# A change to a kernel

A Trainium2 kernel in raw Bass. Each change is traced through the code before it is run; then its result is given, and at the end why.

## The inputs

The reference program's inputs, by name, type and shape:

~~~text
x: float32 [4, 512, 128]
ctx_1024: float32 [4, 32, 128]
L0_attn_Wq: float32 [128, 128]
L0_attn_Wk: float32 [128, 128]
L0_attn_Wv: float32 [128, 128]
L0_attn_Wo: float32 [128, 128]
L0_attn_bo: float32 [128]
L0_xattn_Wq: float32 [128, 1024]
L0_xattn_bq: float32 [1024]
L0_xattn_Wk: float32 [128, 1024]
L0_xattn_bk: float32 [1024]
L0_xattn_Wv: float32 [128, 1024]
L0_xattn_bv: float32 [1024]
L0_xattn_Wo: float32 [1024, 128]
L0_xattn_bo: float32 [128]
L0_ffn_router_w: float32 [128, 8]
L0_ffn_gate_proj: float32 [8, 128, 352]
L0_ffn_up_proj: float32 [8, 128, 352]
L0_ffn_down_proj: float32 [8, 352, 128]
~~~

## The kernel

This version passes the check below. Parts that the changes do not touch are left out, as marked.

~~~python
from contextlib import ExitStack
import concourse.bass as bass
from concourse import mybir
F32 = mybir.dt.float32
BF16 = mybir.dt.bfloat16
F16 = mybir.dt.float16
I32 = mybir.dt.int32
ALU = mybir.AluOpType
ACT = mybir.ActivationFunctionType
AX = mybir.AxisListType
P = 128
B, T, D = 4, 512, 128
NTOK = B * T
NT = NTOK // P
TPB = T // P
H1, DH = 16, 8
H2, DX, M = 16, 64, 32
HM = H2 * M
BM = B * M
NPAIR = H2 // 2
KT4 = HM // P
E, F = 8, 352
NF = -(-F // P)
FP = NF * P
TOPK = 2
NPK = TOPK * NT
NSLOT = TOPK * NTOK // P + E - 1
UNR = 3
NIT = NSLOT // UNR
EPS_Z = 1e-6
EPS_LN = 1e-5
BIG = 1e30
assert NIT * UNR == NSLOT
C_ID = 0
C_TRI = C_ID + P
C_BLK = C_TRI + P
C_SEG = C_BLK + P
C_REV = C_SEG + P
C_IOTA = C_REV + P
C_ONES = C_IOTA + P
C_J128 = C_ONES + P
C_TOK = C_J128 + NSLOT
C_DUMMY = C_TOK + NPK
C_HALF = C_DUMMY + NSLOT
C_EPS = C_HALF + 16
C_NEG = C_EPS + 1
NCONST = C_NEG + 1
B_ID, B_STRICT, B_ONE, B_MASK = 0, P, 2 * P, 3 * P
NCONSTB = B_MASK + HM
SEMS = """ld_x ld_w1 ld_const ld_constb ld_ctx ld_wkv ld_wq ld_bias ld_wo2 ld_gu ld_dn ld_bo1
 kt_ps vt_ps kt_sb vt_sb g_ps g_sb c_ps c_hi c_r1 c_mid c_r2 c_split csT_ps csT_sb crow_zero crow_ld
 vwt_ps vwt_sb vw_ps vw_sb xb_ready
 qkv_ps er_ready v_ready feat kc_ready kq_ready den_ready z_ready kv_ready u0_ps u1_ps qu_ready intra_ready
# ... lines 54 to 58 left out
def decoder_layer(nc, xn, xT, wqkv, wo1, bo1, consts, constb, ctxT, wk, wv, wqT, biases, wo2, router,
                  wgu, wdn, out):
    x2_dram = nc.dram_tensor("x2_rows", (NTOK, D), F32, kind="Internal").ap()
    y_dram = nc.dram_tensor("expert_rows", (TOPK * NTOK + NSLOT * P, D), F32, kind="Internal").ap()
    with ExitStack() as ctx:
        def sb(name, shape, dt=F32):
            return ctx.enter_context(nc.sbuf_tensor(name, shape, dt))
        S = {n: ctx.enter_context(nc.semaphore(n)) for n in SEMS}
        xt_loaded = [ctx.enter_context(nc.semaphore(f"xt_loaded{c}")) for c in range(TPB)]
        x2_stored = [ctx.enter_context(nc.semaphore(f"x2_stored{c}")) for c in range(TPB)]
        y_ld = [ctx.enter_context(nc.semaphore(f"y_ld{g}")) for g in range(4)]
        xg_loaded = [ctx.enter_context(nc.semaphore(f"xg_loaded{c}")) for c in range(UNR)]
        y_scattered = [ctx.enter_context(nc.semaphore(f"y_scattered{c}")) for c in range(UNR)]
        c32 = sb("c32", [P, NCONST])
        cb = sb("cb", [P, NCONSTB], BF16)
        wqkv_sb = sb("wqkv_sb", [P, 3 * D])
        wo1_sb = sb("wo1_sb", [P, D])
        bo1_sb = sb("bo1_sb", [P, D])
        router_sb = sb("router_sb", [P, E])
        wgu_sb = sb("wgu_sb", [P, E * 2 * FP])
        wdn_sb = sb("wdn_sb", [P, E * NF * D])
        ident, tri = c32[:, C_ID:C_ID + P], c32[:, C_TRI:C_TRI + P]
        blockmask, segment = c32[:, C_BLK:C_BLK + P], c32[:, C_SEG:C_SEG + P]
        identb, strictb, onesb = cb[:, B_ID:B_ID + P], cb[:, B_STRICT:B_STRICT + P], cb[:, B_ONE:B_ONE + P]
        causalb = cb[:, B_MASK:B_MASK + HM]
        ctx_sb = sb("ctx_sb", [P, BM])
        early = sb("early", [P, 8 * H2 * DX])
        part = lambda k, n=1: early[:, k * H2 * DX:(k + n) * H2 * DX]
        wk_sb, wv_sb = part(0), part(1)
        wq_sb = part(2).rearrange("p (q d) -> p q d", q=NPAIR)
        wo2_sb = part(3).rearrange("p (q d) -> p q d", q=NPAIR)
        kT = part(4).rearrange("p (q m) -> p q m", q=NPAIR)
        vT = part(5).rearrange("p (q m) -> p q m", q=NPAIR)
        vwT = part(6, 2).rearrange("p (b m) -> p b m", b=B)
        yk = part(0, 4).rearrange("p (k n d) -> p k n d", k=TOPK, d=D)
        z = part(4, 2).rearrange("p (n d) -> p n d", d=D)
        zn = part(6, 2).rearrange("p (n d) -> p n d", d=D)
        bias_sb = sb("bias_sb", [P, 3 * NPAIR + 1])
        G = sb("G", [P, B, HM])
        VW = sb("VW", [P, B, KT4 * D])
        c_r = sb("c_r", [P, 2, H2])
        c_parts = sb("c_parts", [P, 3, H2], BF16)
        c_partsT = sb("c_partsT", [H2, 3, BM], BF16)
        crow = sb("crow", [P, B, HM], BF16)
        x_all = sb("x_all", [P, NT, D])
        xb_all = sb("xb_all", [P, NT, D])
        xT_sb = sb("xT_sb", [P, TPB, P])
# ... lines 106 to 112 left out
        Z = sb("Z", [P, H1])
# ... lines 114 to 184 left out
        ps = [ctx.enter_context(nc.psum_tensor(f"bank{i}", [P, 512], F32)) for i in range(8)]
        block = ctx.enter_context(nc.Block())
        def tile_steps(eng, step, lag):
            for c in range(TPB):
                step(0, c)
            with eng.Fori(1, B) as b:
                for c in range(TPB):
                    step(b, c)
            for c in range(lag):
                step(B, c)
        def on(b, c, lag):
            return not isinstance(b, int) or 0 <= TPB * b + c - lag < NT
        def cnt_of(b, c, lag):
            return TPB * b + (c - lag + 1)
        def carries(b, c, lag):
            k = c - lag
            return 3 * (b + k // TPB) + k % TPB
        def wait(eng, sem, v):
            if not isinstance(v, int) or v > 0:
                eng.wait_ge(sem, v)
        @block.sync
        def _(sp):
            sp.dma_start(xT_sb[:, 0, :], xT[:, 0:P]).then_inc(xt_loaded[0], 16)
            sp.dma_start(wqkv_sb[:], wqkv).then_inc(S["ld_w1"], 16)
            sp.dma_start(ctx_sb[:], ctxT).then_inc(S["ld_ctx"], 16)
            sp.dma_start(wk_sb, wk).then_inc(S["ld_wkv"], 16)
            sp.dma_start(wv_sb, wv).then_inc(S["ld_wkv"], 16)
            sp.dma_start(bias_sb[:], biases).then_inc(S["ld_bias"], 16)
            sp.dma_start(c32[:], consts).then_inc(S["ld_const"], 16)
            sp.dma_start(wq_sb, wqT).then_inc(S["ld_wq"], 16)
            sp.dma_start(wo2_sb, wo2).then_inc(S["ld_wo2"], 16)
            sp.dma_start(cb[:], constb).then_inc(S["ld_constb"], 16)
            sp.dma_start(x_all[:], xn.rearrange("(n p) d -> p n d", p=P)).then_inc(S["ld_x"], 16)
            sp.dma_start(bo1_sb[:], bo1.partition_broadcast(P)).then_inc(S["ld_bo1"], 16)
            sp.dma_start(wo1_sb[:], wo1).then_inc(S["ld_w1"], 16)
            sp.dma_start(router_sb[:], router).then_inc(S["ld_w1"], 16)
            for c in range(1, TPB):
                sp.dma_start(xT_sb[:, c, :], xT[:, c * P:(c + 1) * P]).then_inc(xt_loaded[c], 16)
            sp.wait_ge(S["csT_sb"], 1)
            sp.wait_ge(S["crow_zero"], 1)
            for k in range(3):
                for b in range(B):
                    sp.dma_start(crow[k:k + 1, b, :].rearrange("o (h m) -> o h m", m=M),
                                 c_partsT[:, k, b * M:(b + 1) * M]).then_inc(S["crow_ld"], 16)
            sp.dma_start(wgu_sb[:], wgu).then_inc(S["ld_gu"], 16)
            sp.dma_start(wdn_sb[:], wdn).then_inc(S["ld_dn"], 16)
            def step(b, c):
                if not isinstance(b, int) or b < B - 1:
                    sp.wait_ge(S["qkv_ps"], cnt_of(b, c, 0))
                    sp.dma_start(xT_sb[:, c, :], xT[:, bass.ds((b + 1) * T + c * P, P)]).then_inc(xt_loaded[c], 16)
                if on(b, c, 4):
                    sp.wait_ge(S["x2_ready"], cnt_of(b, c, 4))
                    sp.dma_start(x2_dram[bass.ds((b - 1) * T + c * P, P), :],
                                 x2_ring[:, c, :]).then_inc(x2_stored[c], 16)
            for c in range(TPB):
                step(0, c)
            with sp.Fori(1, B - 1) as b:
                for c in range(TPB):
                    step(b, c)
            for b in (B - 1, B):
                for c in range(TPB):
                    step(b, c)
            for c in range(TPB):
                sp.wait_ge(x2_stored[c], 16 * (B + 1))
            sp.dma_start(x2_all[:], x2_dram.rearrange("(n p) d -> p n d", p=P)).then_inc(S["x2_ld"], 16)
            for k in range(UNR):
                sp.wait_ge(y_scattered[k], 16 * NIT)
            yv = y_dram[0:TOPK * NTOK, :].rearrange("(k n p) d -> p k n d", p=P, k=TOPK)
            for g in range(4):
                for k in range(TOPK):
                    sp.dma_start(yk[:, k, 4 * g:4 * g + 4, :], yv[:, k, 4 * g:4 * g + 4, :]).then_inc(y_ld[g], 16)
            ov = out.rearrange("(n p) d -> p n d", p=P)
            for g in range(4):
                sp.wait_ge(S["zn_ready"], g + 1)
                sp.dma_start(ov[:, 4 * g:4 * g + 4, :], zn[:, 4 * g:4 * g + 4, :]).then_inc(S["out_st"], 16)
            sp.wait_ge(S["out_st"], 64)
        @block.tensor
        def _(pe):
            mm = nc.tensor.matmul
            pe.wait_ge(S["ld_ctx"], 16)
            pe.wait_ge(S["ld_wkv"], 32)
            for w, bank, done in ((wk_sb, 0, "kt_ps"), (wv_sb, 2, "vt_ps")):
                for q in range(NPAIR):
                    last = mm(ps[bank + q // 4][:, (q % 4) * BM:(q % 4 + 1) * BM], w[:, q * P:(q + 1) * P],
                              ctx_sb[:], start=True, stop=True)
                last.then_inc(S[done], 1)
            pe.wait_ge(S["kt_sb"], 1)
            pe.wait_ge(S["ld_wq"], 16)
            for h in range(H2):
                r = slice(DX * (h // NPAIR), DX * (h // NPAIR) + DX)
                last = mm(ps[4 + h // 4][:, (h % 4) * BM:(h % 4 + 1) * BM], wq_sb[r, h % NPAIR, :], kT[r, h % NPAIR, :],
                          start=True, stop=True)
                if h % 4 == 3:
                    last.then_inc(S["g_ps"], 1)
            for h in range(H2):
                r = slice(DX * (h // NPAIR), DX * (h // NPAIR) + DX)
                last = mm(ps[h // NPAIR][:, h % NPAIR:h % NPAIR + 1], kT[r, h % NPAIR, :],
                          bias_sb[r, 2 * NPAIR + h % NPAIR:2 * NPAIR + h % NPAIR + 1],
                          start=True, stop=True)
            last.then_inc(S["c_ps"], 1)
            pe.wait_ge(S["vt_sb"], 1)
            pe.wait_ge(S["ld_wo2"], 16)
            for h in range(H2):
                r = slice(DX * (h // NPAIR), DX * (h // NPAIR) + DX)
                if h % 4 == 0:
                    pe.wait_ge(S["g_sb"], h // 4 + 1)
                last = mm(ps[4 + h // 4][:, (h % 4) * BM:(h % 4 + 1) * BM], wo2_sb[r, h % NPAIR, :], vT[r, h % NPAIR, :],
                          start=True, stop=True)
                if h % 4 == 3:
                    last.then_inc(S["vwt_ps"], 1)
            pe.wait_ge(S["c_split"], 1)
            pe.wait_ge(S["ld_constb"], 16)
            for k in range(3):
                last = nc.tensor.transpose(ps[2].bitcast(BF16)[0:H2, k * BM:(k + 1) * BM], c_parts[:, k, :], identb)
            last.then_inc(S["csT_ps"], 1)
            pe.wait_ge(S["vwt_sb"], 4)
            pe.wait_ge(S["ld_const"], 16)
            for b in range(B):
                for k in range(KT4):
                    last = nc.tensor.transpose(ps[4 + b][:, k * D:(k + 1) * D], vwT[:, b, k * P:(k + 1) * P], ident)
                last.then_inc(S["vw_ps"], 1)
            def step(b, c):
                n = lambda lag: cnt_of(b, c, lag)
                carried = c > 0
                batch = lambda lag: b + (c - lag) // TPB
                row = lambda t, bb: t[:, bb, :] if isinstance(bb, int) else t[:, bass.ds(bb, 1), :]
                if on(b, c, 0):
                    pe.wait_ge(xt_loaded[c], 16 * (b + 1))
                    mm(ps[0][:, 0:3 * D], xT_sb[:, c, :], wqkv_sb[:], start=True, stop=True).then_inc(S["qkv_ps"], 1)
                if on(b, c, 2):
                    pe.wait_ge(S["x1_ready"], n(2))
                    nc.tensor.transpose(ps[4][:, 2 * P:3 * P], x1[:, (c - 2) % TPB, :], ident).then_inc(S["x1t_ps"], 1)
                if on(b, c, 3):
                    pe.wait_ge(S["pn_ready"], n(3))
# ... lines 319 to 322 left out
                    last.then_inc(S["pt_ps"], 1)
                if on(b, c, 2):
                    pe.wait_ge(S["x1t_sb"], n(2))
                    bb = batch(2)
                    first = (c - 2) % TPB == 0
                    mm(ps[5][:], x1T[:], row(G, bb), start=True, stop=False)
                    last = mm(ps[5][:], onesb, row(crow, bb), start=False, stop=not first)
# ... lines 330 to 351 left out
                if on(b, c, 0) and carried:
                    pe.wait_ge(S["feat"], n(0))
                    pe.wait_ge(S["v_ready"], n(0))
                    nc.tensor.transpose(ps[0][:, 0:P], qk[:, c % 2, 0:D], ident).then_inc(S["qt_ps"], 1)
                if on(b, c, 4):
                    pe.wait_ge(S["x2t_sb"], n(4))
                    mm(ps[4][:, P:P + E], x2T[:], router_sb[:], start=True, stop=True).then_inc(S["rt_ps"], 1)
                def running_sum(k):
                    mm(ps[1 + k][:], tri, kv[:, c % 2, k * 512:(k + 1) * 512], start=True,
                       stop=True).then_inc(S[f"u{k}_ps"], 1)
                if on(b, c, 0):
                    pe.wait_ge(S["kv_ready"], n(0))
                    running_sum(0)
                if on(b, c, 0):
                    running_sum(1)
                if on(b, c, 0) and carried:
                    pe.wait_ge(S["qt_sb"], carries(b, c, 0))
                    wait(pe, S["y1_ready"], n(1))
                    mm(ps[7][:, 2 * P:2 * P + D], qT[:], sblk[:], start=True, stop=True).then_inc(S["inter_ps"], 1)
                if on(b, c, 0) and c < TPB - 1:
                    if not carried:
                        wait(pe, S["sblk_ready"], carries(b, c, 0))
                    mm(ps[3][:, 0:D], qk[:, c % 2, D:2 * D], vn[:, c % 2, :], start=c == 0, stop=True,
                       skip_group_check=True).then_inc(S["s_ps"], 1)
            pe.wait_ge(S["crow_ld"], 3 * B * 16)
            pe.wait_ge(S["vw_sb"], 4)
            pe.wait_ge(S["ld_w1"], 48)
            tile_steps(pe, step, 4)
            pe.wait_ge(S["onehot_ready"], 1)
            hb = hotb[:].rearrange("p n e -> p (n e)")
            mm(ps[0][:, 0:P], strictb, hb, start=True, stop=True)
            mm(ps[0][:, P:2 * P], onesb, hb, start=True, stop=True).then_inc(S["rank_ps"], 1)
            for i in range(NPK):
                if i % 8 == 0:
# ... lines 386 to 429 left out
        @block.scalar
        def _(ac):
            act_f = nc.scalar.activation
            for g in range(4):
                ac.wait_ge(S["g_ps"], g + 1)
                act_f(G[:, :, g * P:(g + 1) * P].rearrange("p b (h m) -> p h b m", m=M),
                      ps[4 + g][:].rearrange("p (h b m) -> p h b m", b=B, m=M), ACT.Copy).then_inc(S["g_sb"], 1)
            ac.wait_ge(S["csT_ps"], 1)
            act_f(c_partsT[:].rearrange("p k m -> p (k m)"), ps[2].bitcast(BF16)[0:H2, 0:3 * BM], ACT.Copy).then_inc(S["csT_sb"], 1)
            for b in range(B):
                ac.wait_ge(S["vw_ps"], b + 1)
                act_f(VW[:, b, :], ps[4 + b][:], ACT.Copy).then_inc(S["vw_sb"], 1)
            def step(b, c):
                n = lambda lag: cnt_of(b, c, lag)
                if on(b, c, 0):
                    s2 = c % 2
                    ac.wait_ge(S["qkv_ps"], n(0))
                    act_f(ex[:, s2, :], ps[0][:, 0:2 * D], ACT.Exp)
                    act_f(rl[:, s2, :], ps[0][:, 0:2 * D], ACT.Relu).then_inc(S["er_ready"], 1)
                if on(b, c, 2):
                    ac.wait_ge(S["x1t_ps"], n(2))
                    act_f(x1T[:], ps[4][:, 2 * P:3 * P], ACT.Copy).then_inc(S["x1t_sb"], 1)
                if on(b, c, 0):
                    act_f(vn[:, c % 2, :], ps[0][:, 2 * D:3 * D], ACT.Copy).then_inc(S["v_ready"], 1)
                if on(b, c, 3):
                    ac.wait_ge(S["pt_ps"], n(3))
                    act_f(pT[:], ps[6][:], ACT.Copy).then_inc(S["pt_sb"], 1)
                if on(b, c, 4):
                    ac.wait_ge(S["nb2_ready"], n(4))
                    ac.wait_ge(x2_stored[c], 16 * b)
                    act_f(x2_ring[:, c, :], y2[:, c % 2, :], ACT.Identity, bias=nb2[:, c % 2:c % 2 + 1],
                          scale=rs2[:, c % 2:c % 2 + 1]).then_inc(S["x2_ready"], 1)
                if on(b, c, 1):
                    ac.wait_ge(S["outT_ps"], n(1))
                    act_f(oT[:], ps[7][:, 0:P], ACT.Copy).then_inc(S["oT_sb"], 1)
                if on(b, c, 4):
                    ac.wait_ge(S["x2t_ps"], n(4))
                    act_f(x2T[:], ps[4][:, 0:P], ACT.Copy).then_inc(S["x2t_sb"], 1)
                if on(b, c, 0) and c > 0:
                    ac.wait_ge(S["qt_ps"], carries(b, c, 0))
                    act_f(qT[:], ps[0][:, 0:P], ACT.Copy).then_inc(S["qt_sb"], 1)
                if on(b, c, 2):
                    ac.wait_ge(S["sd_ready"], n(2))
                    act_f(pr[:, c % 2, :], pr[:, c % 2, :], ACT.Exp, scale=float(DX) ** -0.5).then_inc(S["exp_ready"], 1)
                if on(b, c, 1):
                    s2 = (c - 1) % 2
                    ac.wait_ge(S["nb1_ready"], n(1))
                    act_f(x1[:, (c - 1) % TPB, :], y1[:, s2, :], ACT.Identity, bias=nb1[:, s2:s2 + 1],
                          scale=rs1[:, s2:s2 + 1]).then_inc(S["x1_ready"], 1)
            tile_steps(ac, step, 4)
            ac.wait_ge(S["dl_ready"], 1)
            act_f(e2[:], dl[:], ACT.Exp).then_inc(S["e2_ready"], 1)
            ac.wait_ge(S["idx_ready"], 1)
            ac.wait_ge(S["ld_gu"], 16)
            def estep(i, u):
                has = lambda lag: not isinstance(i, int) or 0 <= UNR * i + u - lag < NSLOT
                n = lambda lag: UNR * i + (u - lag + 1)
# ... lines 487 to 506 left out
        def _(pool):
            g = nc.gpsimd
            g.memset(crow[:], 0.0).then_inc(S["crow_zero"], 1)
            pool.wait_ge(S["ld_x"], 16)
            pool.wait_ge(S["ld_bo1"], 16)
            g.tensor_tensor(xb_all[:], x_all[:], bo1_sb[:].unsqueeze(1).broadcast_to([P, NT, D]),
                            ALU.add).then_inc(S["xb_ready"], 1)
            pool.wait_ge(S["ld_const"], 16)
            half = c32[:, C_HALF:C_HALF + 1]
            eps = c32[:, C_EPS:C_EPS + 1]
            neg1 = c32[:, C_NEG:C_NEG + 1]
            def normaliser(k, mv, rs, nb, s2, n):
                pool.wait_ge(S[f"var{k}_ready"], n)
                g.tensor_tensor(negm[:, k - 1:k], mv[:, s2, 0:1], neg1, ALU.mult)
                g.tensor_tensor(ve[:, k - 1:k], mv[:, s2, 1:2], eps, ALU.add).then_inc(S[f"ve{k}_ready"], 1)
                pool.wait_ge(S[f"ve{k}_ready"], n)
                g.tensor_tensor(rs[:, s2:s2 + 1], ve[:, k - 1:k], half, ALU.pow).then_inc(S[f"rs{k}_ready"], 1)
                pool.wait_ge(S[f"rs{k}_ready"], n)
                g.tensor_tensor(nb[:, s2:s2 + 1], rs[:, s2:s2 + 1], negm[:, k - 1:k],
                                ALU.mult).then_inc(S[f"nb{k}_ready"], 1)
            def step(b, c):
                n = lambda lag: cnt_of(b, c, lag)
                if on(b, c, 0):
                    s2 = c % 2
                    pool.wait_ge(S["feat"], n(0))
                    pool.wait_ge(S["v_ready"], n(0))
                    g.tensor_tensor(kv[:, s2, :].rearrange("p (d h e) -> p d h e", d=DH, e=DH),
                                    qk[:, s2, D:2 * D].rearrange("p (d h) -> p d h", d=DH).unsqueeze(3)
                                    .broadcast_to([P, DH, H1, DH]),
                                    vn[:, s2, :].rearrange("p (h e) -> p h e", e=DH).unsqueeze(1)
                                    .broadcast_to([P, DH, H1, DH]), ALU.mult).then_inc(S["kv_ready"], 1)
                if on(b, c, 1):
                    normaliser(1, mv1, rs1, nb1, (c - 1) % 2, n(1))
                if on(b, c, 2):
                    s2 = (c - 2) % 2
                    pool.wait_ge(S["rsm_ready"], n(2))
                    g.tensor_tensor(pn[:, s2, :].rearrange("p (h m) -> p h m", m=M),
                                    pr[:, s2, :].rearrange("p (h m) -> p h m", m=M),
                                    rsm[:, s2, :].unsqueeze(2).broadcast_to([P, H2, M]), ALU.mult).then_inc(S["pn_ready"], 1)
                if on(b, c, 3):
                    normaliser(2, mv2, rs2, nb2, (c - 3) % 2, n(3))
# ... lines 548 to 563 left out
            for q in range(4):
                pool.wait_ge(S["z_var"], q + 1)
                sl = slice(4 * q, 4 * q + 4)
                g.tensor_tensor(vez[:, sl], mvz[:, sl, 1], eps.broadcast_to([P, 4]), ALU.add).then_inc(S["z_ve"], 1)
                pool.wait_ge(S["z_ve"], q + 1)
                g.tensor_tensor(rsz[:, sl], vez[:, sl], c32[:, C_HALF:C_HALF + 4], ALU.pow).then_inc(S["z_rs"], 1)
        @block.vector
        def _(dv):
            v = nc.vector
            TT, TS, STT = v.tensor_tensor, v.tensor_scalar, v.scalar_tensor_tensor
            dv.wait_ge(S["ld_bias"], 16)
            for t, bank, col, src, done in ((kT, 0, 0, "kt_ps", "kt_sb"), (vT, 2, NPAIR, "vt_ps", "vt_sb")):
                dv.wait_ge(S[src], 1)
                for k in range(2):
                    last = TT(t[:, 4 * k:4 * k + 4, :], ps[bank + k][:].rearrange("p (q m) -> p q m", q=4),
                              bias_sb[:, col + 4 * k:col + 4 * k + 4].unsqueeze(2).broadcast_to([P, 4, BM]), ALU.add)
                last.then_inc(S[done], 1)
            dv.wait_ge(S["c_ps"], 1)
            for g in range(2):
                hs = slice(g * NPAIR, g * NPAIR + NPAIR)
                last = v.tensor_copy(c_parts[:, 0, hs], ps[g][:, 0:NPAIR])
            last.then_inc(S["c_hi"], 1)
            dv.wait_ge(S["c_hi"], 1)
            for g in range(2):
                hs = slice(g * NPAIR, g * NPAIR + NPAIR)
                last = TT(c_r[:, 0, hs], ps[g][:, 0:NPAIR], c_parts[:, 0, hs], ALU.subtract)
            last.then_inc(S["c_r1"], 1)
            dv.wait_ge(S["c_r1"], 1)
            v.tensor_copy(c_parts[:, 1, :], c_r[:, 0, :]).then_inc(S["c_mid"], 1)
            dv.wait_ge(S["c_mid"], 1)
            TT(c_r[:, 1, :], c_r[:, 0, :], c_parts[:, 1, :], ALU.subtract).then_inc(S["c_r2"], 1)
            dv.wait_ge(S["c_r2"], 1)
            v.tensor_copy(c_parts[:, 2, :], c_r[:, 1, :]).then_inc(S["c_split"], 1)
            for k in range(4):
                dv.wait_ge(S["vwt_ps"], k + 1)
                src = ps[4 + k][:].rearrange("p (h b m) -> p h b m", b=B, m=M)
                dst = vwT[:, :, k * P:(k + 1) * P].rearrange("p b (h m) -> p h b m", m=M)
                if k == 0:
                    TS(dst[:, 0], src[:, 0], bias_sb[:, 3 * NPAIR:3 * NPAIR + 1], None, ALU.add)
                    v.tensor_copy(dst[:, 1:4], src[:, 1:4]).then_inc(S["vwt_sb"], 1)
                else:
                    v.tensor_copy(dst, src).then_inc(S["vwt_sb"], 1)
            dv.wait_ge(S["xb_ready"], 1)
            dv.wait_ge(S["ld_const"], 16)
            for c in range(TPB):
                dv.sem_inc(x2_stored[c], 16)
            v.memset(kcq[:, D:D + H1], EPS_Z)
            def step(b, c):
# ... lines 612 to 623 left out
                if on(b, c, 1) and (c - 1) % TPB:
                    dv.wait_ge(S["intra_ready"], n(1))
                    dv.wait_ge(S["inter_ps"], carries(b, c, 1))
                    TT(osum[:], ps[7][:, 2 * P:2 * P + D], intra[:], ALU.add).then_inc(S["comb_ready"], 1)
                if on(b, c, 0):
                    dv.wait_ge(S["feat"], n(0))
                    v.tensor_tensor_scan(kcum[:], segment, qk[:, c % 2, D:2 * D], 0.0,
                                         ALU.mult, ALU.add).then_inc(S["kc_ready"], 1)
                if on(b, c, 1):
                    o3 = on_t[:].rearrange("p (h e) -> p h e", e=DH)
# ... lines 634 to 652 left out
                if on(b, c, 2):
                    s2 = (c - 2) % 2
                    dv.wait_ge(S["max_ready"], n(2))
                    TT(pr[:, s2, :].rearrange("p (h m) -> p h m", m=M), s3,
                       mx[:].unsqueeze(2).broadcast_to([P, H2, M]), ALU.subtract).then_inc(S["sd_ready"], 1)
                if on(b, c, 0):
                    dv.wait_ge(S["den_ready"], n(0))
                    v.reciprocal(Z[:], den[:]).then_inc(S["z_ready"], 1)
                if on(b, c, 1):
                    dv.wait_ge(S["wo_ps"], n(1))
                    TT(y1[:, (c - 1) % 2, :].unsqueeze(1), ps[7][:, P:P + D].unsqueeze(1), tile(xb_all, 1),
                       ALU.add).then_inc(S["y1_ready"], 1)
                if on(b, c, 3):
                    dv.wait_ge(S["pv_ps"], n(3))
                    TT(y2[:, (c - 3) % 2, :], ps[6][:, 0:D], x1[:, (c - 3) % TPB, :], ALU.add).then_inc(S["y2_ready"], 1)
                if on(b, c, 1):
                    dv.wait_ge(S["y1_ready"], n(1))
# ... lines 670 to 682 left out
                if on(b, c, 2):
                    s2 = (c - 2) % 2
                    dv.wait_ge(S["exp_ready"], n(2))
                    v.tensor_reduce(sm[:], pr[:, s2, :].rearrange("p (h m) -> p h m", m=M), AX.X, ALU.add).then_inc(S["sum_ready"], 1)
                if on(b, c, 3):
                    v.bn_aggr(mv2[:, (c - 3) % 2, :], st[:, 1, :]).then_inc(S["var2_ready"], 1)
                if on(b, c, 2):
                    dv.wait_ge(S["sum_ready"], n(2))
                    v.reciprocal(rsm[:, (c - 2) % 2, :], sm[:]).then_inc(S["rsm_ready"], 1)
                def q_times_sum(k):
                    dv.wait_ge(S[f"u{k}_ps"], n(0))
                    return TT(qu[:, 512 * k:512 * k + 512].rearrange("p (a e) -> p a e", e=DH),
                              ps[1 + k][:].rearrange("p (a e) -> p a e", e=DH),
                              qk[:, c % 2, 64 * k:64 * k + 64].unsqueeze(2).broadcast_to([P, 64, DH]), ALU.mult)
# ... lines 697 to 701 left out
            count = [0]
            def then(ins):
                count[0] += 1
                ins.then_inc(S["route"], 1)
                dv.wait_ge(S["route"], count[0])
            dv.wait_ge(S["logits_ready"], NT)
            rev = c32[:, C_REV:C_REV + P].rearrange("p (n e) -> p n e", e=E)
            lane = lambda t: t.unsqueeze(2).broadcast_to([P, NT, E])
            for k in range(TOPK):
                src = logits if k == 0 else l2nd
# ... lines 712 to 784 left out
            def norm_group(q):
                dv.wait_ge(S["z_rs"], q + 1)
                for t in range(4 * q, 4 * q + 4):
                    last = TS(zn[:, t, :], z[:, t, :], mvz[:, t, 0:1], rsz[:, t:t + 1], ALU.subtract, ALU.mult)
                last.then_inc(S["zn_ready"], 1)
# ... lines 790 to 801 left out
def layout(inputs):
# ... lines 803 to 806 left out
    wqkv = np.concatenate([dh(a["L0_attn_Wq"]), dh(a["L0_attn_Wk"]), a["L0_attn_Wv"]], axis=1)
    pairs = lambda w: w.reshape(-1, 2, NPAIR, DX).transpose(0, 2, 1, 3).reshape(-1, H2 * DX)
    two = lambda v: pairs(v).reshape(NPAIR, P).T
    biases = np.concatenate([two(a["L0_xattn_bk"]), two(a["L0_xattn_bv"]), two(a["L0_xattn_bq"]),
                             a["L0_xattn_bo"].reshape(D, 1)], axis=1)
    dn = a["L0_ffn_down_proj"]
    wdn = np.zeros((E, FP, D), dn.dtype)
# ... lines 814 to 834 left out
    cb = np.zeros((P, NCONSTB), np.float32)
# ... lines 836 to 847 left out
def kernel(**inputs):
# ... lines 849 to 853 left out
    for name, value in layout(inputs).items():
        value = np.ascontiguousarray(value)
        arrays[f"in_{name}"] = value
        args.append(nc.dram_tensor(f"in_{name}", value.shape, mybir.dt.from_np(value.dtype), kind="ExternalInput").ap())
    out = nc.dram_tensor("out_rows", (NTOK, D), F32, kind="ExternalOutput").ap()
# ... lines 859 to 862 left out
~~~

## The check

Each version is built for the chip and then run in the instruction-level simulator with its race detector on. The run must end, and the outputs must be finite and agree with the reference within bounds. A version can fail by a data race, a semaphore race, a deadlock, NaN or inf, wrong values, a read of memory that it has not written, or a refusal by the build. The simulator fills memory that was never written with NaN and refuses most reads of bytes that still belong to an earlier tile.

## Change 1, to the kernel above

~~~diff
--- before.py
+++ after.py
@@ -45,9 +45,10 @@
 C_EPS = C_HALF + 16
 C_NEG = C_EPS + 1
 NCONST = C_NEG + 1
+VWT_BANK = (1, 2, 6, 1)
 B_ID, B_STRICT, B_ONE, B_MASK = 0, P, 2 * P, 3 * P
 NCONSTB = B_MASK + HM
-SEMS = """ld_x ld_w1 ld_const ld_constb ld_ctx ld_wkv ld_wq ld_bias ld_wo2 ld_gu ld_dn ld_bo1
+SEMS = """ld_x ld_wqkv ld_w1 ld_const ld_tables ld_constb ld_ctx ld_wkv ld_wq ld_bias ld_wo2 ld_gu ld_dn ld_bo1
  kt_ps vt_ps kt_sb vt_sb g_ps g_sb c_ps c_hi c_r1 c_mid c_r2 c_split csT_ps csT_sb crow_zero crow_ld
  vwt_ps vwt_sb vw_ps vw_sb xb_ready
  qkv_ps er_ready v_ready feat kc_ready kq_ready den_ready z_ready kv_ready u0_ps u1_ps qu_ready intra_ready
@@ -93,7 +94,7 @@
         yk = part(0, 4).rearrange("p (k n d) -> p k n d", k=TOPK, d=D)
         z = part(4, 2).rearrange("p (n d) -> p n d", d=D)
         zn = part(6, 2).rearrange("p (n d) -> p n d", d=D)
-        bias_sb = sb("bias_sb", [P, 3 * NPAIR + 1])
+        bias_sb = sb("bias_sb", [P, 2 * NPAIR + H2 + 1])
         G = sb("G", [P, B, HM])
         VW = sb("VW", [P, B, KT4 * D])
         c_r = sb("c_r", [P, 2, H2])
@@ -204,22 +205,26 @@
                 eng.wait_ge(sem, v)
         @block.sync
         def _(sp):
+            x_rows = xn.rearrange("(n p) d -> p n d", p=P)
             sp.dma_start(xT_sb[:, 0, :], xT[:, 0:P]).then_inc(xt_loaded[0], 16)
-            sp.dma_start(wqkv_sb[:], wqkv).then_inc(S["ld_w1"], 16)
+            sp.dma_start(wqkv_sb[:], wqkv).then_inc(S["ld_wqkv"], 16)
+            sp.dma_start(c32[:, 0:C_REV], consts[:, 0:C_REV]).then_inc(S["ld_const"], 16)
             sp.dma_start(ctx_sb[:], ctxT).then_inc(S["ld_ctx"], 16)
             sp.dma_start(wk_sb, wk).then_inc(S["ld_wkv"], 16)
+            sp.dma_start(bias_sb[:], biases).then_inc(S["ld_bias"], 16)
             sp.dma_start(wv_sb, wv).then_inc(S["ld_wkv"], 16)
-            sp.dma_start(bias_sb[:], biases).then_inc(S["ld_bias"], 16)
-            sp.dma_start(c32[:], consts).then_inc(S["ld_const"], 16)
-            sp.dma_start(wq_sb, wqT).then_inc(S["ld_wq"], 16)
-            sp.dma_start(wo2_sb, wo2).then_inc(S["ld_wo2"], 16)
-            sp.dma_start(cb[:], constb).then_inc(S["ld_constb"], 16)
-            sp.dma_start(x_all[:], xn.rearrange("(n p) d -> p n d", p=P)).then_inc(S["ld_x"], 16)
+            sp.dma_start(xT_sb[:, 1, :], xT[:, P:2 * P]).then_inc(xt_loaded[1], 16)
+            sp.dma_start(x_all[:, 0:TPB, :], x_rows[:, 0:TPB, :]).then_inc(S["ld_x"], 16)
             sp.dma_start(bo1_sb[:], bo1.partition_broadcast(P)).then_inc(S["ld_bo1"], 16)
             sp.dma_start(wo1_sb[:], wo1).then_inc(S["ld_w1"], 16)
+            sp.dma_start(wq_sb, wqT).then_inc(S["ld_wq"], 16)
+            sp.dma_start(cb[:], constb).then_inc(S["ld_constb"], 16)
+            sp.dma_start(c32[:, C_REV:NCONST], consts[:, C_REV:NCONST]).then_inc(S["ld_tables"], 16)
+            sp.dma_start(wo2_sb, wo2).then_inc(S["ld_wo2"], 16)
+            for c in range(2, TPB):
+                sp.dma_start(xT_sb[:, c, :], xT[:, c * P:(c + 1) * P]).then_inc(xt_loaded[c], 16)
             sp.dma_start(router_sb[:], router).then_inc(S["ld_w1"], 16)
-            for c in range(1, TPB):
-                sp.dma_start(xT_sb[:, c, :], xT[:, c * P:(c + 1) * P]).then_inc(xt_loaded[c], 16)
+            sp.dma_start(x_all[:, TPB:, :], x_rows[:, TPB:, :]).then_inc(S["ld_x"], 16)
             sp.wait_ge(S["csT_sb"], 1)
             sp.wait_ge(S["crow_zero"], 1)
             for k in range(3):
@@ -261,54 +266,68 @@
         @block.tensor
         def _(pe):
             mm = nc.tensor.matmul
-            pe.wait_ge(S["ld_ctx"], 16)
-            pe.wait_ge(S["ld_wkv"], 32)
-            for w, bank, done in ((wk_sb, 0, "kt_ps"), (wv_sb, 2, "vt_ps")):
-                for q in range(NPAIR):
-                    last = mm(ps[bank + q // 4][:, (q % 4) * BM:(q % 4 + 1) * BM], w[:, q * P:(q + 1) * P],
-                              ctx_sb[:], start=True, stop=True)
-                last.then_inc(S[done], 1)
-            pe.wait_ge(S["kt_sb"], 1)
-            pe.wait_ge(S["ld_wq"], 16)
-            for h in range(H2):
-                r = slice(DX * (h // NPAIR), DX * (h // NPAIR) + DX)
-                last = mm(ps[4 + h // 4][:, (h % 4) * BM:(h % 4 + 1) * BM], wq_sb[r, h % NPAIR, :], kT[r, h % NPAIR, :],
-                          start=True, stop=True)
-                if h % 4 == 3:
-                    last.then_inc(S["g_ps"], 1)
-            for h in range(H2):
-                r = slice(DX * (h // NPAIR), DX * (h // NPAIR) + DX)
-                last = mm(ps[h // NPAIR][:, h % NPAIR:h % NPAIR + 1], kT[r, h % NPAIR, :],
-                          bias_sb[r, 2 * NPAIR + h % NPAIR:2 * NPAIR + h % NPAIR + 1],
-                          start=True, stop=True)
-            last.then_inc(S["c_ps"], 1)
-            pe.wait_ge(S["vt_sb"], 1)
-            pe.wait_ge(S["ld_wo2"], 16)
-            for h in range(H2):
-                r = slice(DX * (h // NPAIR), DX * (h // NPAIR) + DX)
-                if h % 4 == 0:
-                    pe.wait_ge(S["g_sb"], h // 4 + 1)
-                last = mm(ps[4 + h // 4][:, (h % 4) * BM:(h % 4 + 1) * BM], wo2_sb[r, h % NPAIR, :], vT[r, h % NPAIR, :],
-                          start=True, stop=True)
-                if h % 4 == 3:
-                    last.then_inc(S["vwt_ps"], 1)
-            pe.wait_ge(S["c_split"], 1)
-            pe.wait_ge(S["ld_constb"], 16)
-            for k in range(3):
-                last = nc.tensor.transpose(ps[2].bitcast(BF16)[0:H2, k * BM:(k + 1) * BM], c_parts[:, k, :], identb)
-            last.then_inc(S["csT_ps"], 1)
-            pe.wait_ge(S["vwt_sb"], 4)
-            pe.wait_ge(S["ld_const"], 16)
-            for b in range(B):
-                for k in range(KT4):
-                    last = nc.tensor.transpose(ps[4 + b][:, k * D:(k + 1) * D], vwT[:, b, k * P:(k + 1) * P], ident)
-                last.then_inc(S["vw_ps"], 1)
+            def context_stage(k):
+                if k == 0:
+                    pe.wait_ge(S["ld_ctx"], 16)
+                    for w, bank, done in ((wk_sb, 4, "kt_ps"), (wv_sb, 6, "vt_ps")):
+                        pe.wait_ge(S["ld_wkv"], 16 if bank == 4 else 32)
+                        for q in range(NPAIR):
+                            last = mm(ps[bank + q // 4][:, (q % 4) * BM:(q % 4 + 1) * BM], w[:, q * P:(q + 1) * P],
+                                      ctx_sb[:], start=True, stop=True)
+                        last.then_inc(S[done], 1)
+                if k == 1:
+                    pe.wait_ge(S["kt_sb"], 1)
+                    pe.wait_ge(S["vt_sb"], 1)
+                    for q in range(NPAIR):
+                        last = mm(ps[6][:, 2 * q:2 * q + 2], kT[:, q, :],
+                                  bias_sb[:, 2 * NPAIR + 2 * q:2 * NPAIR + 2 * q + 2], start=True, stop=True)
+                    last.then_inc(S["c_ps"], 1)
+                    pe.wait_ge(S["ld_wq"], 16)
+                    for h in range(H2):
+                        if h % 4 == 0 and h // 4 >= 2:
+                            pe.wait_ge(S["g_sb"], h // 4 - 1)
+                        r = slice(DX * (h // NPAIR), DX * (h // NPAIR) + DX)
+                        last = mm(ps[4 + h // 4 % 2][:, (h % 4) * BM:(h % 4 + 1) * BM], wq_sb[r, h % NPAIR, :],
+                                  kT[r, h % NPAIR, :], start=True, stop=True)
+                        if h % 4 == 3:
+                            last.then_inc(S["g_ps"], 1)
+                    pe.wait_ge(S["c_split"], 1)
+                    pe.wait_ge(S["ld_constb"], 16)
+                    for t in range(3):
+                        last = nc.tensor.transpose(ps[6].bitcast(BF16)[0:H2, t * BM:(t + 1) * BM], c_parts[:, t, :], identb)
+                    last.then_inc(S["csT_ps"], 1)
+                if k == 2:
+                    pe.wait_ge(S["ld_wo2"], 16)
+                    pe.wait_ge(S["csT_sb"], 1)
+                    for h in range(H2):
+                        if h == 3 * 4:
+                            pe.wait_ge(S["vwt_sb"], 1)
+                        r = slice(DX * (h // NPAIR), DX * (h // NPAIR) + DX)
+                        last = mm(ps[VWT_BANK[h // 4]][:, (h % 4) * BM:(h % 4 + 1) * BM], wo2_sb[r, h % NPAIR, :],
+                                  vT[r, h % NPAIR, :], start=True, stop=True)
+                        if h % 4 == 3:
+                            last.then_inc(S["vwt_ps"], 1)
+                    pe.wait_ge(S["vwt_sb"], 4)
+                if k == 3:
+                    for b in range(B):
+                        if b >= 2:
+                            pe.wait_ge(S["vw_sb"], b - 1)
+                        for t in range(KT4):
+                            last = nc.tensor.transpose(ps[4 + 2 * (b % 2)][:, t * D:(t + 1) * D],
+                                                       vwT[:, b, t * P:(t + 1) * P], ident)
+                        last.then_inc(S["vw_ps"], 1)
+                    pe.wait_ge(S["vw_sb"], 4)
             def step(b, c):
                 n = lambda lag: cnt_of(b, c, lag)
                 carried = c > 0
                 batch = lambda lag: b + (c - lag) // TPB
                 row = lambda t, bb: t[:, bb, :] if isinstance(bb, int) else t[:, bass.ds(bb, 1), :]
-                if on(b, c, 0):
+                first_batch = isinstance(b, int) and b == 0
+                if on(b, c, 0):
+                    if first_batch and c == 0:
+                        pe.wait_ge(S["ld_wqkv"], 16)
+                    if first_batch and c == 1:
+                        pe.wait_ge(S["ld_w1"], 16)
                     pe.wait_ge(xt_loaded[c], 16 * (b + 1))
                     mm(ps[0][:, 0:3 * D], xT_sb[:, c, :], wqkv_sb[:], start=True, stop=True).then_inc(S["qkv_ps"], 1)
                 if on(b, c, 2):
@@ -323,6 +342,9 @@
                     last.then_inc(S["pt_ps"], 1)
                 if on(b, c, 2):
                     pe.wait_ge(S["x1t_sb"], n(2))
+                    if first_batch and c == 2:
+                        pe.wait_ge(S["g_sb"], 4)
+                        pe.wait_ge(S["crow_ld"], 3 * B * 16)
                     bb = batch(2)
                     first = (c - 2) % TPB == 0
                     mm(ps[5][:], x1T[:], row(G, bb), start=True, stop=False)
@@ -359,6 +381,9 @@
                 def running_sum(k):
                     mm(ps[1 + k][:], tri, kv[:, c % 2, k * 512:(k + 1) * 512], start=True,
                        stop=True).then_inc(S[f"u{k}_ps"], 1)
+                if first_batch and c < 3:
+                    context_stage(c)
+                    pe.wait_ge(S["ld_const"], 16)
                 if on(b, c, 0):
                     pe.wait_ge(S["kv_ready"], n(0))
                     running_sum(0)
@@ -373,9 +398,10 @@
                         wait(pe, S["sblk_ready"], carries(b, c, 0))
                     mm(ps[3][:, 0:D], qk[:, c % 2, D:2 * D], vn[:, c % 2, :], start=c == 0, stop=True,
                        skip_group_check=True).then_inc(S["s_ps"], 1)
-            pe.wait_ge(S["crow_ld"], 3 * B * 16)
-            pe.wait_ge(S["vw_sb"], 4)
-            pe.wait_ge(S["ld_w1"], 48)
+                if first_batch and c == 2:
+                    context_stage(3)
+                if first_batch and c == 3:
+                    pe.wait_ge(S["ld_w1"], 32)
             tile_steps(pe, step, 4)
             pe.wait_ge(S["onehot_ready"], 1)
             hb = hotb[:].rearrange("p n e -> p (n e)")
@@ -430,15 +456,19 @@
         @block.scalar
         def _(ac):
             act_f = nc.scalar.activation
-            for g in range(4):
-                ac.wait_ge(S["g_ps"], g + 1)
-                act_f(G[:, :, g * P:(g + 1) * P].rearrange("p b (h m) -> p h b m", m=M),
-                      ps[4 + g][:].rearrange("p (h b m) -> p h b m", b=B, m=M), ACT.Copy).then_inc(S["g_sb"], 1)
-            ac.wait_ge(S["csT_ps"], 1)
-            act_f(c_partsT[:].rearrange("p k m -> p (k m)"), ps[2].bitcast(BF16)[0:H2, 0:3 * BM], ACT.Copy).then_inc(S["csT_sb"], 1)
-            for b in range(B):
-                ac.wait_ge(S["vw_ps"], b + 1)
-                act_f(VW[:, b, :], ps[4 + b][:], ACT.Copy).then_inc(S["vw_sb"], 1)
+            def context_stage(k):
+                if k == 1:
+                    for g in range(4):
+                        ac.wait_ge(S["g_ps"], g + 1)
+                        act_f(G[:, :, g * P:(g + 1) * P].rearrange("p b (h m) -> p h b m", m=M),
+                              ps[4 + g % 2][:].rearrange("p (h b m) -> p h b m", b=B, m=M), ACT.Copy).then_inc(S["g_sb"], 1)
+                    ac.wait_ge(S["csT_ps"], 1)
+                    act_f(c_partsT[:].rearrange("p k m -> p (k m)"), ps[6].bitcast(BF16)[0:H2, 0:3 * BM],
+                          ACT.Copy).then_inc(S["csT_sb"], 1)
+                if k == 3:
+                    for b in range(B):
+                        ac.wait_ge(S["vw_ps"], b + 1)
+                        act_f(VW[:, b, :], ps[4 + 2 * (b % 2)][:], ACT.Copy).then_inc(S["vw_sb"], 1)
             def step(b, c):
                 n = lambda lag: cnt_of(b, c, lag)
                 if on(b, c, 0):
@@ -468,6 +498,8 @@
                 if on(b, c, 0) and c > 0:
                     ac.wait_ge(S["qt_ps"], carries(b, c, 0))
                     act_f(qT[:], ps[0][:, 0:P], ACT.Copy).then_inc(S["qt_sb"], 1)
+                if isinstance(b, int) and b == 0 and c == 1:
+                    context_stage(1)
                 if on(b, c, 2):
                     ac.wait_ge(S["sd_ready"], n(2))
                     act_f(pr[:, c % 2, :], pr[:, c % 2, :], ACT.Exp, scale=float(DX) ** -0.5).then_inc(S["exp_ready"], 1)
@@ -476,6 +508,8 @@
                     ac.wait_ge(S["nb1_ready"], n(1))
                     act_f(x1[:, (c - 1) % TPB, :], y1[:, s2, :], ACT.Identity, bias=nb1[:, s2:s2 + 1],
                           scale=rs1[:, s2:s2 + 1]).then_inc(S["x1_ready"], 1)
+                if isinstance(b, int) and b == 0 and c == 2:
+                    context_stage(3)
             tile_steps(ac, step, 4)
             ac.wait_ge(S["dl_ready"], 1)
             act_f(e2[:], dl[:], ACT.Exp).then_inc(S["e2_ready"], 1)
@@ -507,11 +541,11 @@
         def _(pool):
             g = nc.gpsimd
             g.memset(crow[:], 0.0).then_inc(S["crow_zero"], 1)
-            pool.wait_ge(S["ld_x"], 16)
-            pool.wait_ge(S["ld_bo1"], 16)
-            g.tensor_tensor(xb_all[:], x_all[:], bo1_sb[:].unsqueeze(1).broadcast_to([P, NT, D]),
-                            ALU.add).then_inc(S["xb_ready"], 1)
-            pool.wait_ge(S["ld_const"], 16)
+            def first_residual(k, lo, hi):
+                pool.wait_ge(S["ld_x"], 16 * (k + 1))
+                pool.wait_ge(S["ld_bo1"], 16)
+                g.tensor_tensor(xb_all[:, lo:hi, :], x_all[:, lo:hi, :], bo1_sb[:].unsqueeze(1).broadcast_to([P, hi - lo, D]),
+                                ALU.add).then_inc(S["xb_ready"], 1)
             half = c32[:, C_HALF:C_HALF + 1]
             eps = c32[:, C_EPS:C_EPS + 1]
             neg1 = c32[:, C_NEG:C_NEG + 1]
@@ -535,6 +569,12 @@
                                     .broadcast_to([P, DH, H1, DH]),
                                     vn[:, s2, :].rearrange("p (h e) -> p h e", e=DH).unsqueeze(1)
                                     .broadcast_to([P, DH, H1, DH]), ALU.mult).then_inc(S["kv_ready"], 1)
+                if isinstance(b, int) and b == 0 and c == 0:
+                    first_residual(0, 0, TPB)
+                if isinstance(b, int) and b == 0 and c == 1:
+                    pool.wait_ge(S["ld_tables"], 16)
+                if isinstance(b, int) and b == 0 and c == 2:
+                    first_residual(1, TPB, NT)
                 if on(b, c, 1):
                     normaliser(1, mv1, rs1, nb1, (c - 1) % 2, n(1))
                 if on(b, c, 2):
@@ -571,40 +611,38 @@
         def _(dv):
             v = nc.vector
             TT, TS, STT = v.tensor_tensor, v.tensor_scalar, v.scalar_tensor_tensor
-            dv.wait_ge(S["ld_bias"], 16)
-            for t, bank, col, src, done in ((kT, 0, 0, "kt_ps", "kt_sb"), (vT, 2, NPAIR, "vt_ps", "vt_sb")):
-                dv.wait_ge(S[src], 1)
-                for k in range(2):
-                    last = TT(t[:, 4 * k:4 * k + 4, :], ps[bank + k][:].rearrange("p (q m) -> p q m", q=4),
-                              bias_sb[:, col + 4 * k:col + 4 * k + 4].unsqueeze(2).broadcast_to([P, 4, BM]), ALU.add)
-                last.then_inc(S[done], 1)
-            dv.wait_ge(S["c_ps"], 1)
-            for g in range(2):
-                hs = slice(g * NPAIR, g * NPAIR + NPAIR)
-                last = v.tensor_copy(c_parts[:, 0, hs], ps[g][:, 0:NPAIR])
-            last.then_inc(S["c_hi"], 1)
-            dv.wait_ge(S["c_hi"], 1)
-            for g in range(2):
-                hs = slice(g * NPAIR, g * NPAIR + NPAIR)
-                last = TT(c_r[:, 0, hs], ps[g][:, 0:NPAIR], c_parts[:, 0, hs], ALU.subtract)
-            last.then_inc(S["c_r1"], 1)
-            dv.wait_ge(S["c_r1"], 1)
-            v.tensor_copy(c_parts[:, 1, :], c_r[:, 0, :]).then_inc(S["c_mid"], 1)
-            dv.wait_ge(S["c_mid"], 1)
-            TT(c_r[:, 1, :], c_r[:, 0, :], c_parts[:, 1, :], ALU.subtract).then_inc(S["c_r2"], 1)
-            dv.wait_ge(S["c_r2"], 1)
-            v.tensor_copy(c_parts[:, 2, :], c_r[:, 1, :]).then_inc(S["c_split"], 1)
-            for k in range(4):
-                dv.wait_ge(S["vwt_ps"], k + 1)
-                src = ps[4 + k][:].rearrange("p (h b m) -> p h b m", b=B, m=M)
-                dst = vwT[:, :, k * P:(k + 1) * P].rearrange("p b (h m) -> p h b m", m=M)
+            def context_stage(k):
                 if k == 0:
-                    TS(dst[:, 0], src[:, 0], bias_sb[:, 3 * NPAIR:3 * NPAIR + 1], None, ALU.add)
-                    v.tensor_copy(dst[:, 1:4], src[:, 1:4]).then_inc(S["vwt_sb"], 1)
-                else:
-                    v.tensor_copy(dst, src).then_inc(S["vwt_sb"], 1)
-            dv.wait_ge(S["xb_ready"], 1)
-            dv.wait_ge(S["ld_const"], 16)
+                    dv.wait_ge(S["ld_bias"], 16)
+                    for t, bank, col, src, done in ((kT, 4, 0, "kt_ps", "kt_sb"), (vT, 6, NPAIR, "vt_ps", "vt_sb")):
+                        dv.wait_ge(S[src], 1)
+                        for i in range(2):
+                            last = TT(t[:, 4 * i:4 * i + 4, :], ps[bank + i][:].rearrange("p (q m) -> p q m", q=4),
+                                      bias_sb[:, col + 4 * i:col + 4 * i + 4].unsqueeze(2).broadcast_to([P, 4, BM]), ALU.add)
+                        last.then_inc(S[done], 1)
+                if k == 1:
+                    dv.wait_ge(S["c_ps"], 1)
+                    c_all = ps[6][:, 0:H2].rearrange("p (q t) -> p t q", t=2)
+                    heads = lambda t: t.rearrange("p (t q) -> p t q", t=2)
+                    v.tensor_copy(heads(c_parts[:, 0, :]), c_all).then_inc(S["c_hi"], 1)
+                    dv.wait_ge(S["c_hi"], 1)
+                    TT(heads(c_r[:, 0, :]), c_all, heads(c_parts[:, 0, :]), ALU.subtract).then_inc(S["c_r1"], 1)
+                    dv.wait_ge(S["c_r1"], 1)
+                    v.tensor_copy(c_parts[:, 1, :], c_r[:, 0, :]).then_inc(S["c_mid"], 1)
+                    dv.wait_ge(S["c_mid"], 1)
+                    TT(c_r[:, 1, :], c_r[:, 0, :], c_parts[:, 1, :], ALU.subtract).then_inc(S["c_r2"], 1)
+                    dv.wait_ge(S["c_r2"], 1)
+                    v.tensor_copy(c_parts[:, 2, :], c_r[:, 1, :]).then_inc(S["c_split"], 1)
+                if k == 2:
+                    for i in range(4):
+                        dv.wait_ge(S["vwt_ps"], i + 1)
+                        src = ps[VWT_BANK[i]][:].rearrange("p (h b m) -> p h b m", b=B, m=M)
+                        dst = vwT[:, :, i * P:(i + 1) * P].rearrange("p b (h m) -> p h b m", m=M)
+                        if i == 0:
+                            TS(dst[:, 0], src[:, 0], bias_sb[:, 2 * NPAIR + H2:2 * NPAIR + H2 + 1], None, ALU.add)
+                            v.tensor_copy(dst[:, 1:4], src[:, 1:4]).then_inc(S["vwt_sb"], 1)
+                        else:
+                            v.tensor_copy(dst, src).then_inc(S["vwt_sb"], 1)
             for c in range(TPB):
                 dv.sem_inc(x2_stored[c], 16)
             v.memset(kcq[:, D:D + H1], EPS_Z)
@@ -627,6 +665,8 @@
                     TT(osum[:], ps[7][:, 2 * P:2 * P + D], intra[:], ALU.add).then_inc(S["comb_ready"], 1)
                 if on(b, c, 0):
                     dv.wait_ge(S["feat"], n(0))
+                    if isinstance(b, int) and b == 0 and c == 0:
+                        dv.wait_ge(S["ld_const"], 16)
                     v.tensor_tensor_scan(kcum[:], segment, qk[:, c % 2, D:2 * D], 0.0,
                                          ALU.mult, ALU.add).then_inc(S["kc_ready"], 1)
                 if on(b, c, 1):
@@ -659,6 +699,8 @@
                     dv.wait_ge(S["den_ready"], n(0))
                     v.reciprocal(Z[:], den[:]).then_inc(S["z_ready"], 1)
                 if on(b, c, 1):
+                    if isinstance(b, int) and b == 0:
+                        dv.wait_ge(S["xb_ready"], min(c, 2))
                     dv.wait_ge(S["wo_ps"], n(1))
                     TT(y1[:, (c - 1) % 2, :].unsqueeze(1), ps[7][:, P:P + D].unsqueeze(1), tile(xb_all, 1),
                        ALU.add).then_inc(S["y1_ready"], 1)
@@ -689,6 +731,8 @@
                 if on(b, c, 2):
                     dv.wait_ge(S["sum_ready"], n(2))
                     v.reciprocal(rsm[:, (c - 2) % 2, :], sm[:]).then_inc(S["rsm_ready"], 1)
+                if isinstance(b, int) and b == 0:
+                    context_stage(c)
                 def q_times_sum(k):
                     dv.wait_ge(S[f"u{k}_ps"], n(0))
                     return TT(qu[:, 512 * k:512 * k + 512].rearrange("p (a e) -> p a e", e=DH),
@@ -705,6 +749,7 @@
                 ins.then_inc(S["route"], 1)
                 dv.wait_ge(S["route"], count[0])
             dv.wait_ge(S["logits_ready"], NT)
+            dv.wait_ge(S["ld_tables"], 16)
             rev = c32[:, C_REV:C_REV + P].rearrange("p (n e) -> p n e", e=E)
             lane = lambda t: t.unsqueeze(2).broadcast_to([P, NT, E])
             for k in range(TOPK):
@@ -807,7 +852,10 @@
     wqkv = np.concatenate([dh(a["L0_attn_Wq"]), dh(a["L0_attn_Wk"]), a["L0_attn_Wv"]], axis=1)
     pairs = lambda w: w.reshape(-1, 2, NPAIR, DX).transpose(0, 2, 1, 3).reshape(-1, H2 * DX)
     two = lambda v: pairs(v).reshape(NPAIR, P).T
-    biases = np.concatenate([two(a["L0_xattn_bk"]), two(a["L0_xattn_bv"]), two(a["L0_xattn_bq"]),
+    bq = np.zeros((2, DX, NPAIR, 2), a["L0_xattn_bq"].dtype)
+    for t in range(2):
+        bq[t, :, :, t] = two(a["L0_xattn_bq"]).reshape(2, DX, NPAIR)[t]
+    biases = np.concatenate([two(a["L0_xattn_bk"]), two(a["L0_xattn_bv"]), bq.reshape(P, H2),
                              a["L0_xattn_bo"].reshape(D, 1)], axis=1)
     dn = a["L0_ffn_down_proj"]
     wdn = np.zeros((E, FP, D), dn.dtype)
~~~

### Trace

1. Hunks in order.
 - Constants: `VWT_BANK = (1, 2, 6, 1)`; new semaphores `ld_wqkv`, `ld_tables`.
 - `bias_sb` grows from 25 to 33 columns.
 - SP: the loads are reordered. `c32` is split at `C_REV` over `ld_const`/`ld_tables`. `x_all` is split into two DMAs, both on `ld_x`. `wqkv` leaves `ld_w1`, so `ld_w1` carries `wo1` then `router`. `ld_wkv` still carries `wk` then `wv`.
 - PE: the context prologue becomes `context_stage(0..3)` inside steps (0,0) to (0,2), on banks 4-7, then 4/5/6, then 1/2/6/1, then 4/6. Load waits move into the steps.
 - ACT and DVE: matching stages in the same steps.
 - Pool: `first_residual` in two parts; `ld_tables` wait at c = 1.
 - DVE: `ld_const`, `xb_ready` and `ld_tables` waits move.
 - `layout`: `bq` is spread into two columns per pair.

2. Bias layout. Is the paired matmul the same sum? `kT[:, q, :]` has 128 rows, t*64+d. `bq[t, :, :, t]` fills column 2q+t only in the rows of half t and leaves zero elsewhere. So output column 2q+t is head t*8+q. `c_all` views 16 columns as `(q t) -> t q` and `heads` as `(t q)`, which matches h = t*8+q. Width 16+16+1 = 33, and the last column is 2*8+16 = 32, which is the index used for `bo`. The values agree. PE reads `bias_sb` with no `ld_bias` wait of its own, but `kt_sb` comes from DVE, which waited for `ld_bias`.

3. Context banks, stages 0 and 1. kt uses 4/5 and vt uses 6/7. Stage 1 waits `kt_sb` and `vt_sb` before it writes bank 6 (c) and banks 4/5 (G). For g = 2, PE waits `g_sb` 1; for g = 3, `g_sb` 2; each frees the bank being reused. The three bf16 transposes into bank 6 follow `c_split`, which DVE reaches after both its reads of `c_all`. At c = 2 the x1 transpose writes bank 4 before the new `g_sb` 4 wait. Does it meet ACT still reading G from bank 4? It waits `x1_ready` 1, which ACT raises in step (0,1) after `context_stage(1)`; the Trainium skill states that the ScalarE queue is strict FIFO. Bank 5 is then guarded directly by `g_sb` 4.

4. Stages 2 and 3. `VWT_BANK` writes bank 1, 2, 6, then 1 again after `vwt_sb` 1. Bank 6 is guarded by `csT_sb`. Banks 1 and 2 held the running sums of step 1, read by DVE; the line guarding that reuse is among the left-out PE lines, and the ordinary `running_sum` of step 2 needs the same guard. `running_sum(0)` of step 2 follows `vwt_sb` 4, so it does not overwrite live vwt data. Stage 3 uses banks 4, 6, 4, 6 with `vw_sb` 1 and 2 for the reuse and `vw_sb` 4 at the end, before the lag-3 work touches bank 6.

5. Can the interleaving deadlock? PE step (0,0) waits only on loads inside stage 0. DVE reaches stage 0 after `z_ready`. PE stage 1 needs `kt_sb`/`vt_sb` (DVE step 0), `g_sb` (ACT step 1, placed after `qT`, whose transpose PE issued earlier) and `c_split` (DVE step 1). DVE step 1 waits `xb_ready` min(1,2) = 1, raised by Pool in step 0. At c = 2 it waits 2, raised by Pool in step 2 after `kv_ready`, before the normaliser. SP's `csT_sb` wait now stands after every load these stages need. No cycle shows in the printed lines.

6. Constants. `ident`, `tri` and `segment` lie below `C_REV`: PE waits `ld_const` at c = 0 before `running_sum`, and the `qk` transpose first comes at c = 1. DVE waits it before the scan. `half`, `eps` and `neg1` lie above `C_REV`; Pool waits `ld_tables` at c = 1 before the first normaliser. DVE waits it before `rev`. Each of these two semaphores has a single DMA, so 16 means that DMA is complete.

7. Shared load semaphores. In the old code `ld_wkv` was waited at 32, its total, `ld_w1` at 48, its total, and `ld_x` had one DMA. Now:
 - `pe.wait_ge(S["ld_wkv"], 16 if bank == 4 else 32)`, with `wk` and `wv` each adding 16;
 - `pool.wait_ge(S["ld_x"], 16 * (k + 1))`, with two `x_all` DMAs each adding 16;
 - `if first_batch and c == 1: pe.wait_ge(S["ld_w1"], 16)`, with `wo1` and `router` each adding 16.
 
 Does 16 name the first DMA? SP issues `wk`, then `bias`, then `wv`, with no wait between. Both `wk` and `wv` may therefore be in flight at once. The Trainium skill says a DMA's increment of 16 is made of separate per-engine +1 writes, that completion is not FIFO per issuing engine, and that two in-flight DMAs on one semaphore let a wait for the first pass before it has landed. By hand: `wk` has landed on 12 engines and `wv` on 4, so `ld_wkv` is 16. PE passes the wait and loads `w[:, 0:P]` while 4 engines' share of `wk_sb` is missing.

8. Does any other wait order `wk` before `wv`'s increments? PE's preceding waits are `ld_ctx`, `ld_wqkv`, `xt_loaded[0]` and the step-0 chain; none refers to `wk`, and SP does not wait on PE before issuing `wv`. The order on the SP queue does not settle it, since the skill denies FIFO completion. The later wait at 32 covers only the `vt` products, after the `kt` products have been issued. So the wait at 16 can be met by increments of either DMA.

9. The same test on the other two. For `ld_x`, `bo1`, `wo1`, `wq` and others lie between the two halves, which lengthens the gap but adds no wait. For `ld_w1`, `router` is issued on the same footing. In contrast, `xt_loaded[c]` stays sound: its refill is issued after `qkv_ps`, which itself followed the full earlier count. `crow_ld` is waited at 12*16 = 192, its total.

10. Weighing. Banks, layout and stage order hold as far as the printed lines show. The fault met first is the `ld_wkv` wait at 16, then `ld_x` 16 and `ld_w1` 16: partial-count waits on semaphores fed by two DMAs that nothing orders. The values may well come out right on one schedule, but the ambiguity exists on every schedule, and a race detector that tracks semaphores should report it. The resulting read of `wk_sb` would also be unordered, but the semaphore is the source. The forecast is a semaphore race.

Verdict before the run: it fails with a semaphore race (chance of passing: 17 in 100).

### Result

The version failed with a semaphore race.

~~~text
SemaphoreRace: PE (I-226) waits for semaphore $107 ld_wkv >= 16, which can be met by SP (I-56) (incremented it to 16) and also by SP (I-58) (incremented it to 32): on hardware the wait may pass after either.
~~~

## Trying a fix

Steps 7 to 9 found it. I-226 is PE's `ld_wkv` wait at 16; I-56 and I-58 are the `wk` and `wv` loads. `ld_x` and `ld_w1` have the same slip. Here each of these separately awaited loads gets its own semaphore; waiting for totals would undo the early starts.

~~~diff
--- before.py
+++ after.py
@@ -49,5 +49,5 @@
 B_ID, B_STRICT, B_ONE, B_MASK = 0, P, 2 * P, 3 * P
 NCONSTB = B_MASK + HM
-SEMS = """ld_x ld_wqkv ld_w1 ld_const ld_tables ld_constb ld_ctx ld_wkv ld_wq ld_bias ld_wo2 ld_gu ld_dn ld_bo1
+SEMS = """ld_x ld_xrest ld_wqkv ld_w1 ld_router ld_const ld_tables ld_constb ld_ctx ld_wkv ld_wv ld_wq ld_bias ld_wo2 ld_gu ld_dn ld_bo1
  kt_ps vt_ps kt_sb vt_sb g_ps g_sb c_ps c_hi c_r1 c_mid c_r2 c_split csT_ps csT_sb crow_zero crow_ld
  vwt_ps vwt_sb vw_ps vw_sb xb_ready
@@ -213,5 +213,5 @@
             sp.dma_start(wk_sb, wk).then_inc(S["ld_wkv"], 16)
             sp.dma_start(bias_sb[:], biases).then_inc(S["ld_bias"], 16)
-            sp.dma_start(wv_sb, wv).then_inc(S["ld_wkv"], 16)
+            sp.dma_start(wv_sb, wv).then_inc(S["ld_wv"], 16)
             sp.dma_start(xT_sb[:, 1, :], xT[:, P:2 * P]).then_inc(xt_loaded[1], 16)
             sp.dma_start(x_all[:, 0:TPB, :], x_rows[:, 0:TPB, :]).then_inc(S["ld_x"], 16)
@@ -224,6 +224,6 @@
             for c in range(2, TPB):
                 sp.dma_start(xT_sb[:, c, :], xT[:, c * P:(c + 1) * P]).then_inc(xt_loaded[c], 16)
-            sp.dma_start(router_sb[:], router).then_inc(S["ld_w1"], 16)
-            sp.dma_start(x_all[:, TPB:, :], x_rows[:, TPB:, :]).then_inc(S["ld_x"], 16)
+            sp.dma_start(router_sb[:], router).then_inc(S["ld_router"], 16)
+            sp.dma_start(x_all[:, TPB:, :], x_rows[:, TPB:, :]).then_inc(S["ld_xrest"], 16)
             sp.wait_ge(S["csT_sb"], 1)
             sp.wait_ge(S["crow_zero"], 1)
@@ -271,5 +271,5 @@
                     pe.wait_ge(S["ld_ctx"], 16)
                     for w, bank, done in ((wk_sb, 4, "kt_ps"), (wv_sb, 6, "vt_ps")):
-                        pe.wait_ge(S["ld_wkv"], 16 if bank == 4 else 32)
+                        pe.wait_ge(S["ld_wkv" if bank == 4 else "ld_wv"], 16)
                         for q in range(NPAIR):
                             last = mm(ps[bank + q // 4][:, (q % 4) * BM:(q % 4 + 1) * BM], w[:, q * P:(q + 1) * P],
@@ -402,5 +402,5 @@
                     context_stage(3)
                 if first_batch and c == 3:
-                    pe.wait_ge(S["ld_w1"], 32)
+                    pe.wait_ge(S["ld_router"], 16)
             tile_steps(pe, step, 4)
             pe.wait_ge(S["onehot_ready"], 1)
@@ -543,5 +543,5 @@
             g.memset(crow[:], 0.0).then_inc(S["crow_zero"], 1)
             def first_residual(k, lo, hi):
-                pool.wait_ge(S["ld_x"], 16 * (k + 1))
+                pool.wait_ge(S["ld_xrest" if k else "ld_x"], 16)
                 pool.wait_ge(S["ld_bo1"], 16)
                 g.tensor_tensor(xb_all[:, lo:hi, :], x_all[:, lo:hi, :], bo1_sb[:].unsqueeze(1).broadcast_to([P, hi - lo, D]),
~~~

After the patch `ld_wkv`, `ld_x` and `ld_w1` each have one DMA and a wait for its full 16, as do `ld_wv`, `ld_xrest` and `ld_router`. Three semaphores are added, likely within the 256 on the core, of which some are reserved. A left-out wait on an old total would now deadlock, and the first message may have hidden a race over a reused bank. The printed bank order holds, so a pass is the likelier outcome. Chance of passing: 83 in 100.

The patched version passed the check.

The run confirms that with `ld_wv`, `ld_xrest` and `ld_router` added the version passes; it was not run on a chip. The patch cures the fault: each of the six loads has its own full count of 16, no order is added, and the early starts stay. The cost is three semaphores. The `ld_x` and `ld_w1` splits had no run of their own. The bank order in the forecast rests partly on left-out lines.

## Why change 1 failed

The deciding rule is from the Trainium skill's DMA page: a DMA's 16 is a sum of increments from engines that finish independently, so while two DMAs on one semaphore are in flight only their total shows that either has landed. Before the change the `ld_wkv` and `ld_w1` waits asked for totals, and `ld_x` had one DMA.

A run on a chip could read stale weights: the skill page reports stale data on trn2 in one test program from this arithmetic. This kernel was not run on a chip.

The trace in hindsight. Step 7 decided it, and step 8 ruled out another ordering; both hold. Step 9 named two further partial waits, `ld_x` at 16 and `ld_w1` at 16. The message does not reach them, and the patched version has neither, since each load has its own semaphore. Step 4 left the reuse of banks 1 and 2 to left-out lines. The patched version keeps the bank and stage order of the failing one, and the check found no fault in it there; that settles nothing about the chip.

To carry over. When a wait asks for less than the total of the DMAs on its semaphore, whether the wait was moved earlier or one DMA was split in two, check that every increment it does not count is ordered after the wait, or after the increments it does count. Where neither holds, give each load that is needed separately its own semaphore, or add such an order.
